# A change to a kernel

A Trainium2 kernel in raw Bass. Each change is traced through the code before it is run; then its result is given, and at the end why.

## The inputs

The reference program's inputs, by name, type and shape:

~~~text
L0_attn_a_hidden_states: float32 [2, 512, 512]
L0_attn_a_q_codes: int32 [512, 4096]
L0_attn_a_q_scales: float32 [4, 4096]
L0_attn_a_k_codes: int32 [512, 1024]
L0_attn_a_k_scales: float32 [4, 1024]
L0_attn_a_v_codes: int32 [512, 1024]
L0_attn_a_v_scales: float32 [4, 1024]
L0_attn_a_o_codes: int32 [4096, 512]
L0_attn_a_o_scales: float32 [32, 512]
L0_attn_b_Wq: float32 [512, 512]
L0_attn_b_Wk: float32 [512, 128]
L0_attn_b_Wv: float32 [512, 128]
L0_attn_b_Wo: float32 [512, 512]
L0_ffn_gate_w: float32 [8, 512]
L0_ffn_lora_A: float32 [8, 64, 512]
L0_ffn_lora_B: float32 [8, 512, 64]
~~~

## The kernel

This version passes the check below. Parts that the changes do not touch are left out, as marked.

~~~python
from contextlib import ExitStack
import numpy as np
import concourse.bass as bass
from concourse import mybir
F32 = mybir.dt.float32
F16 = mybir.dt.float16
BF16 = mybir.dt.bfloat16
I32 = mybir.dt.int32
U32 = mybir.dt.uint32
ALU = mybir.AluOpType
ACT = mybir.ActivationFunctionType
AX = mybir.AxisListType.X
P = 128
B, S, D = 2, 512, 512
TOK = B * S
NT = TOK // P
ST = S // P
KT = D // P
EPS = 1e-5
A_HEADS, KV_HEADS, A_HD = 32, 8, 128
GROUP = A_HEADS // KV_HEADS
B_HEADS, B_HD = 32, 16
B_ST = 4 * B_HD
B_VD = B_HD + 1
# ... lines 25 to 27 left out
PROJ_DN = 2.0 ** -18
PROJ_DN_B = 2.0 ** -15
P_UP = 2.0 ** 15
MASKED = -1e30
S_OFF = [0, P, 3 * P, 6 * P]
TRI = 10 * P
S_BANK = [(0, 0), (1, 0), (0, P), (2, 0)]
S_ORDER = (0, 2, 1, 3)
S_PLACE = {0: 0, 2: 1, 1: 2, 3: 3}
BANK_PLACES = ((0, 2), (2, 3), (3, 4))
P_BLOCKS = 20
P_STEP = 6
# ... lines 40 to 62 stand in the diff
CTX_BANK = 5
B_PT_BANK = [[3, 4, 7], [3, 6, 7]]
LOTS = (("lora_a", "gate", "lora_b"), ("b_q", "b_kv", "b_o"))
WEIGHTS = LOTS[0] + LOTS[1]
W_COLS = {"lora_a": KT * EXPERTS * RANK, "lora_b": KT * D, "b_q": KT * D, "b_kv": KT * 2 * KV_HEADS * B_HD,
# ... lines 68 to 70 left out
def ring_bank(kind, k):
    return RING_BANKS[RING.index((kind, k)) % 4]
def ring_holder(kind, k, first=False, tail=False):
    i = RING.index((kind, k)) - 4
    while True:
# ... lines 76 to 83 stand in the diff
def t_bank(unit):
    return (2, 7)[unit % 2]
def build(nc, t_in, out):
    ctx = ExitStack()
    with ctx:
# ... lines 89 to 92 left out
        bank = [ctx.enter_context(nc.psum_tensor(f"bank{i}", [P, 512], F32)) for i in range(8)]
# ... lines 94 to 118 left out
        assert sum(W_COLS[n] for n in LOTS[1]) == 2 * P_BLOCKS * P
        p_row = bw_hi[:].rearrange("p (i c n) -> p i c n", i=2, n=P)
# ... lines 121 to 127 left out
        c_score = sb("c_score", [P, 2], F32)
# ... lines 129 to 133 left out
        smax = sb("smax", [P, 2, ST], F32)
        shift = sb("shift", [P, 2, ST], F32)
        rsum = sb("rsum", [P, 2, ST], F32)
        rden = sb("rden", [P, 2, ST], F32)
        prob = sb("prob", [P, 2, TRI], F32)
        a_ctx = ExitStack()
        def sa(name, shape, dt):
            return a_ctx.enter_context(nc.sbuf_tensor(name, shape, dt))
        ocode = sa("ocode", [P, GROUP, D], I32)
        ocode_f = ocode[:].bitcast(F32)
        oscale = sa("oscale", [P, GROUP, D], F32)
        kvcode = sa("kvcode", [P, 2, KT, P], I32)
        kvcode_f = kvcode[:].bitcast(F32)
        kvscale = sa("kvscale", [P, 2, KT, P], F32)
        qcode = sa("qcode", [P, KT, 512], I32)
        qcode_f = qcode[:].bitcast(F32)
        qscale = sa("qscale", [P, KT, 512], F32)
        cos_a = sa("cos_a", [P, S], F32)
        sin_a = sa("sin_a", [P, S], F32)
        scn = sa("scn", [P, sum(QUANT_COLS.values())], F32)
        wq_hi = sa("wq_hi", [P, KT, 512], F16)
# ... lines 155 to 162 stand in the diff
        q_hi = arena[:, 0:2048].bitcast(F16).rearrange("p (s n) -> p s n", s=8)
        q_lo = arena[:, 2048:4096].bitcast(F16).rearrange("p (s n) -> p s n", s=8)
        ctx_hi = arena[:, 4096:6144].bitcast(F16).rearrange("p (s n) -> p s n", s=8)
        ctx_lo = arena[:, 6144:8192].bitcast(F16).rearrange("p (s n) -> p s n", s=8)
        k_hi = arena[:, 8192:8704].bitcast(F16).rearrange("p (s n) -> p s n", s=B)
        k_lo = arena[:, 8704:9216].bitcast(F16).rearrange("p (s n) -> p s n", s=B)
        v_hi = arena[:, 9216:9728].bitcast(F16).rearrange("p (s n) -> p s n", s=B)
        v_lo = arena[:, 9728:10240].bitcast(F16).rearrange("p (s n) -> p s n", s=B)
# ... lines 171 to 207 left out
        k_stack = staged("k_stack", [P, 2, KV_HEADS * B_ST], F16)
        stage.close()
# ... lines 210 to 215 stand in the diff
        d_const, d_scale, d_scr, d_out = (sem(n) for n in ("d_const", "d_scale", "d_scr", "d_out"))
        d_x = [sem(f"d_x{b}") for b in range(B)]
# ... lines 218 to 224 left out
        d_code = {n: sem(f"d_code_{n}") for n in ("q", "kv", "o")}
        d_wscale = {n: sem(f"d_wscale_{n}") for n in ("q", "kv", "o")}
        wfull_done, w_first = sem("wfull_done"), sem("w_first")
        whi, w32_done, q_code, kv_code, o_code = (sem(n) for n in ("whi", "w32_done", "q_code", "kv_code", "o_code"))
        q_w, kv_w, o_w = sem("q_w"), sem("kv_w"), sem("o_w")
        proj_ps, proj_read, rot_ready, rothi_done, rot_done, vhi_done = (sem(n) for n in (
            "proj_ps", "proj_read", "rot_ready", "rothi_done", "rot_done", "vhi_done"))
        s_ps, smax_done, shift_done, exp_done, rsum_down, rden_done, phi_done, plo_done = (sem(n) for n in (
            "s_ps", "smax_done", "shift_done", "exp_done", "rsum_down", "rden_done", "phi_done", "plo_done"))
        d_turned = [sem(f"d_turned{i}") for i in range(2)]
        ctx_ps, ctxhi_done, ctx_done, o_ps, o_added = (sem(n) for n in (
            "ctx_ps", "ctxhi_done", "ctx_done", "o_ps", "o_added"))
# ... lines 237 to 305 left out
        def _(pool):
# ... lines 307 to 318 left out
            def dequant(n, code, scale, hi, lo):
                pool.tensor_tensor(hi, code, scale, ALU.mult).then_inc(whi, 1)
                pool.tensor_tensor(code, code, scale, ALU.mult).then_inc(w32_done, 1)
                pool.wait_ge(whi, n + 1)
                pool.wait_ge(w32_done, n + 1)
                return pool.tensor_tensor(lo, code, hi, ALU.subtract)
            def deq_kv(j, i, n):
                pool.wait_ge(kv_code, j + 1)
# ... lines 327 to 366 stand in the diff
            ln_rsqrt(0, ST + 1)
            deq_q(0, 0, 1)
            ln_rsqrt(0, ST + 2)
# ... lines 370 to 379 stand in the diff
                pool.partition_all_reduce(pow_w[:, c], amax_w[:, c], P, bass.bass_isa.ReduceOp.max
                                          ).then_inc(redw[lot], 1)
            def w_low(n, part, parts):
                pool.wait_ge(whi_done, WEIGHTS.index(n) + 1)
                w = W_COLS[n] // parts
                c = slice(part * w, (part + 1) * w)
                pool.tensor_tensor(w_lo[n][:, c], raw[n][:, c], w_hi[n][:, c], ALU.subtract).then_inc(wlo_done, 1)
# ... lines 387 to 456 left out
        def _(act):
# ... lines 458 to 462 left out
            def codes(j, code, code_f, loaded, count, done):
                act.wait_ge(loaded, count)
                act.activation(code_f[:].rearrange("p a b -> p (a b)") if len(code_f.shape) == 3 else
                               code_f[:].rearrange("p i a b -> p (i a b)"),
                               code[:].rearrange("p a b -> p (a b)") if len(code.shape) == 3 else
                               code[:].rearrange("p i a b -> p (i a b)"), ACT.Copy, bias=-8.0).then_inc(done, 1)
# ... lines 469 to 473 left out
            codes(0, qcode, qcode_f, d_code["q"], 16, q_code)
# ... lines 475 to 527 stand in the diff
                if last:
                    for n in LOTS[0]:
                        act.dma_start(raw[n], t_in[n]).then_inc(d_raw[0], 16)
                    return
                for n in ("q", "kv"):
                    load_codes(act, n, j + 1)
                    load_scales(act, n, j + 1)
            def next_o(j, last):
                act.wait_ge(o_w, 4 * j + 4)
                if last:
                    for n in LOTS[1]:
                        act.dma_start(raw[n], t_in[n]).then_inc(d_raw[1], 16)
                    return
# ... lines 541 to 582 stand in the diff
                act.activation(raw[n], raw[n], ACT.Copy, scale=inv_w[:, i:i + 1]).then_inc(w_scaled, 1)
            def w_high(n):
                act.wait_ge(w_scaled, WEIGHTS.index(n) + 1)
                act.activation(w_hi[n][:], raw[n], ACT.Copy).then_inc(whi_done, 1)
# ... lines 587 to 683 left out
        def _(pe):
# ... lines 685 to 687 left out
                return pe.matmul(out_ap, a_lo, b_hi, start=False, stop=(stop and k == n - 1))
# ... lines 689 to 697 stand in the diff
# ... lines 698 to 704 left out
            def ring_wait(j, kind, k, first=False, tail=False):
# ... lines 706 to 728 stand in the diff
                        c0 = (b * ST + t) * P
                        for g in range(KT):
                            mm = three(o_ap[:, t * P:(t + 1) * P], xt_hi[:, g, c0:c0 + P], xt_lo[:, g, c0:c0 + P],
                                       wkv_hi[:, 1, g], wkv_lo[:, 1, g], g, KT)
                else:
                    for g in range(KT):
                        hd = slice(s % GROUP * P, (s % GROUP + 1) * P)
                        a_hi, a_lo = ((wkv_hi[:, 0, g], wkv_lo[:, 0, g]) if kind == "k" else
                                      (wq_hi[:, g, hd], wq_lo[:, g, hd]))
                        mm = three(o_ap[:], a_hi, a_lo, xt_hi[:, g, cols], xt_lo[:, g, cols], g, KT)
# ... lines 739 to 752 stand in the diff
                    pe.matmul(o_ap, q_hi[:, s, qs], k_lo[:, b, 0:w], start=False, stop=False)
                    pe.matmul(o_ap, q_lo[:, s, qs], k_hi[:, b, 0:w], start=False, stop=False)
# ... lines 755 to 770 stand in the diff
                    vs = slice(kt * P, (kt + 1) * P)
                    pe.matmul(o_ap, v_hi[:, b, vs], hi, start=(kt == 0), stop=False)
# ... lines 773 to 817 stand in the diff
                    pe.wait_ge(mt_done, m - 1)
                bk = bank[MT_BANK[m % 2]]
# ... lines 820 to 988 left out
        def _(dve):
# ... lines 990 to 1007 left out
            def ln_stats(c, t):
                i = 3 * (NT * c + t)
                dve.bn_stats(bn[:, t], x[:, t]).then_inc(ln_stat, 1)
                dve.wait_ge(ln_stat, i + 1)
                dve.bn_aggr(mv[:, t], bn[:, t]).then_inc(ln_stat, 1)
                dve.wait_ge(ln_stat, i + 2)
                dve.tensor_scalar(mv[:, t, 1:2], mv[:, t, 1:2], EPS, None, ALU.add).then_inc(ln_stat, 1)
# ... lines 1015 to 1041 left out
            ln_norm(0, 0)
# ... lines 1043 to 1055 stand in the diff
                    ln_norm(0, t + 2)
# ... lines 1057 to 1070 left out
            dve.tensor_tensor(c_score[:, 0:1], pow_q[:, 0:1], pow_q[:, 1:2], ALU.mult).then_inc(chain, 1)
# ... lines 1072 to 1074 left out
            dve.tensor_scalar(c_score[:, 1:2], c_score[:, 0:1], -k_a, None, ALU.mult).then_inc(chain, 1)
# ... lines 1076 to 1094 stand in the diff
                    for c in range(c0, c1):
                        i = S_ORDER[c]
                        o = S_BANK[i][1]
                        dve.tensor_reduce(smax[:, i2, c:c + 1], bank[bk][:, o:o + (i + 1) * P], AX,
                                          ALU.max).then_inc(own, 1)
            def pt_low(count, piece, hi_done, done, scale, hi, lo, banks):
# ... lines 1101 to 1103 left out
                dve.scalar_tensor_tensor(out=lo[:, c], in0=bank[banks[piece]][:, 0:w], scalar=scale, in1=hi[:, c],
                                         op0=ALU.mult, op1=ALU.subtract).then_inc(done, 1)
# ... lines 1106 to 1137 stand in the diff
                dve.tensor_reduce(amax_w[:, i:i + 1], raw[n], AX, ALU.max,
                                  apply_absolute_value=True).then_inc(amaxw_done[i // 3], 1)
            def w_factors(lot):
                power_of_two(pow_w, inv_w, slice(3 * lot, 3 * lot + 3), redw[lot], invw_done[lot])
                p = {n: pow_w[:, i:i + 1] for i, n in enumerate(WEIGHTS)}
                if lot == 0:
                    dve.tensor_tensor(c_ffn[:], p["lora_a"], p["lora_b"], ALU.mult).then_inc(chain, 1)
                    dve.tensor_scalar(c_gate[:], p["gate"], 1.0 / (X_UP * W_UP), None, ALU.mult).then_inc(chain, 1)
                    dve.wait_ge(chain, 10)
                    dve.tensor_scalar(c_ffn[:], c_ffn[:], 1.0 / (32.0 * W_UP), None, ALU.mult).then_inc(chain, 1)
                    return
                k_b = float(B_HD ** -0.5) / 1024.0
                dve.tensor_tensor(c_score_b[:, 0:1], p["b_q"], p["b_kv"], ALU.mult).then_inc(chain, 1)
                dve.tensor_tensor(c_out_b[:], p["b_kv"], p["b_o"], ALU.mult).then_inc(chain, 1)
                dve.wait_ge(chain, 13)
                dve.tensor_scalar(c_out_b[:], c_out_b[:], 1.0 / (32.0 * W_UP), None, ALU.mult).then_inc(chain, 1)
# ... lines 1154 to 1221 stand in the diff
                steps[0] += 1
# ... lines 1223 to 1225 left out
            def gate_choice(ph, h):
                ts = slice(h * HALF, (h + 1) * HALF)
# ... lines 1228 to 1231 left out
                for t in tiles:
                    last = dve.max(top[:, t], lg[:, t])
# ... lines 1234 to 1404 left out
    theta, factor, hi, lo, ctx_len = 500000.0, 32.0, 4.0, 1.0, 1024
    idx = np.arange(0, B_HD, 2, dtype=np.float32) / np.float32(B_HD)
# ... lines 1407 to 1433 left out
    lora_a, lora_b = a["L0_ffn_lora_A"], a["L0_ffn_lora_B"]
# ... lines 1435 to 1440 left out
        "lora_a": tiles(lora_a.reshape(EXPERTS * RANK, D).T),
        "lora_b": tiles(lora_b.transpose(0, 2, 1).reshape(EXPERTS * RANK, D)),
        "b_q": tiles(a["L0_attn_b_Wq"]), "b_o": tiles(a["L0_attn_b_Wo"]),
        "b_kv": tiles(np.concatenate([a["L0_attn_b_Wk"], a["L0_attn_b_Wv"]], axis=1)),
        "gate": tiles(a["L0_ffn_gate_w"].T),
# ... lines 1446 to 1455 left out
~~~

## The check

Each version is built for the chip and then run in the instruction-level simulator with its race detector on. The run must end, and the outputs must be finite and agree with the reference within bounds. A version can fail by a data race, a semaphore race, a deadlock, NaN or inf, wrong values, a read of memory that it has not written, or a refusal by the build. The simulator fills memory that was never written with NaN and refuses most reads of bytes that still belong to an earlier tile.

## Change 1, to the kernel above

~~~diff
--- before.py
+++ after.py
@@ -40,23 +40,29 @@
 HI_AT = [15, 10, 5, 0]
 LO_AT = [4, 3, 2, 1]
 LO_STEP = 5
-PROJ = [("k", 0), ("q", 0), ("q", 1), ("q", 2), ("q", 3), ("v", 0), ("k", 1), ("q", 4), ("q", 5), ("q", 6), ("q", 7),
-        ("v", 1)]
-V_AT = [PROJ.index(("v", b)) for b in range(B)]
+A_ORDER = (3, 0, 2, 1)
+A_TILE = {3: 0, 0: 1, 2: 2, 1: 3}
+A_BANK = {0: (2, 0), 2: (2, P), 1: (3, 0)}
+SUMS_AT = 2 * P
+PROJ = [("k", 0), ("q", 0), ("q", 1), ("q", 2), ("q", 3), ("v", 0), ("k", 1), ("q", 4), ("q", 5), ("v", 1), ("q", 6),
+        ("q", 7)]
+PROJ_AT = {name: i for i, name in enumerate(PROJ)}
+V_AT = [PROJ_AT["v", b] for b in range(B)]
 ROT_AT = [i for i, (n, _) in enumerate(PROJ) if n != "v"]
-HEAD = 3
-UNIT_PROJ = {0: (3,), 1: (4,), 2: (5, 6, 7), 3: (8, 9), 4: (10,), 5: (11,)}
-UNIT_BEFORE = {0: (4, 5), 1: (6, 7)}
-UNIT_OUT = {6: (0, 1), 7: (2, 3)}
-RING_BANKS = (3, 4, 6, 7)
-RING = [("p", 0), ("p", 1), ("p", 2)]
-for _s in range(8):
-    RING += [("p", _i) for _i in UNIT_PROJ.get(_s, ())] + [("b", _t) for _t in UNIT_BEFORE.get(_s, ())]
-    RING += [("o", _t) for _t in UNIT_OUT.get(_s, ())]
-assert len(RING) % 4 == 0 and len(RING) == 20
-CTX_A = 5
+ROT_OF = {idx: u for u, idx in enumerate(ROT_AT)}
+RING_BANKS = (4, 5, 6, 7)
+RING = [("k", 0), ("q", 0),
+        ("cc", 6), ("q", 1), ("q", 2), ("oo", 3),
+        ("cc", 7), ("q", 3), ("v", 0),
+        ("c", 0), ("k", 1), ("oo", 4),
+        ("c", 1), ("q", 4), ("oo", 5), ("oo", 6),
+        ("c", 2), ("q", 5), ("oo", 7), ("v", 1),
+        ("c", 3), ("q", 6), ("q", 7),
+        ("c", 4), ("o", 0), ("o", 1),
+        ("c", 5), ("o", 2)]
+assert len(RING) == 28
 T_OFF = {0: 0, 1: S, 3: S + 3 * P, 2: 2 * S}
-LN_BANK = [(0, 1), (4, 3), (3, 4), (3, 4)]
+LN_BANK = [(0, 1), (2, 3), (3, 4), (3, 4)]
 HALF = NT // 2
 GATE_BANK = [5, 7]
 MT_BANK = [2, 0]
@@ -76,8 +82,8 @@
         back = 1 if i < 0 else 0
         if first and back:
             return None
-        held = RING[i % 20]
-        if (first and held[0] == "b") or (tail and not back and held[0] != "b"):
+        held = RING[i % 28]
+        if (first and held[0] in ("cc", "oo")) or (tail and not back and held[0] not in ("cc", "oo")):
             i -= 4
             continue
         return held[0], held[1], back
@@ -155,8 +161,8 @@
         wq_lo = sa("wq_lo", [P, KT, 512], F16)
         wkv_hi = sa("wkv_hi", [P, 2, KT, P], F16)
         wkv_lo = sa("wkv_lo", [P, 2, KT, P], F16)
-        wo_hi = sa("wo_hi", [P, GROUP, D], F16)
-        wo_lo = sa("wo_lo", [P, GROUP, D], F16)
+        wo_hi = sa("wo_hi", [P, 2, GROUP, D], F16)
+        wo_lo = sa("wo_lo", [P, 2, GROUP, D], F16)
         rt1 = sa("rt1", [P, 2, S], F32)
         rt2 = sa("rt2", [P, 2, S], F32)
         arena = sa("arena", [P, 10 * 1024], F32)
@@ -210,6 +216,11 @@
         ptb_hi = sb("ptb_hi", [P, 2, TRI], F16)
         ptb_lo = sb("ptb_lo", [P, 2, TRI], F16)
         ptb_32 = sb("ptb_32", [P, 2, TRI - 2 * S], F32)
+        def a_bank(i, s):
+            return (s % 2, 0) if i == 3 else A_BANK[i]
+        def turned_back(i, s):
+            pr = bank[s % 2][:] if i == 3 else prob[:, s % 2, S_OFF[i]:S_OFF[i] + (i + 1) * P]
+            return pr.rearrange("p (c n) -> p c n", n=P)[:, ::-1]
         def heads_v(v, t):
             return v[:, t].rearrange("p (h d) -> p h d", d=B_VD)[:, :, 0:B_HD]
         scr = {n: nc.dram_tensor(f"scales_{n}", (P * QUANT_COLS[n],), F32).ap() for n in QUANT}
@@ -327,40 +338,62 @@
                 pool.wait_ge(d_wscale["kv"], 32 * j + 32)
                 flat = lambda a: a[:, i].rearrange("p g n -> p (g n)")
                 dequant(n, flat(kvcode_f), flat(kvscale), flat(wkv_hi), flat(wkv_lo)).then_inc(kv_w, 1)
-            def deq_q(j, g, n):
+            def deq_q(j, h, n):
                 pool.wait_ge(q_code, j + 1)
                 pool.wait_ge(d_wscale["q"], 16 * j + 16)
-                dequant(n, qcode_f[:, g], qscale[:, g], wq_hi[:, g], wq_lo[:, g]).then_inc(q_w, 1)
-            def deq_o(j, g, n):
+                c = slice(h * P, (h + 1) * P)
+                dequant(n, qcode_f[:, :, c], qscale[:, :, c], wq_hi[:, :, c], wq_lo[:, :, c]).then_inc(q_w, 1)
+            def deq_o(j, half, g, n):
                 pool.wait_ge(o_code, j + 1)
                 pool.wait_ge(d_wscale["o"], 16 * j + 16)
-                dequant(n, ocode_f[:, g], oscale[:, g], wo_hi[:, g], wo_lo[:, g]).then_inc(o_w, 1)
-            def rope_add(j, u, idx):
-                pool.wait_ge(proj_read, 12 * j + idx + 1)
+                dequant(n, ocode_f[:, g], oscale[:, g], wo_hi[:, half, g], wo_lo[:, half, g]).then_inc(o_w, 1)
+            def rope_add(j, name):
+                u = ROT_OF[PROJ_AT[name]]
+                pool.wait_ge(proj_read, 12 * j + PROJ_AT[name] + 1)
                 pool.tensor_tensor(rt1[:, u % 2], rt1[:, u % 2], rt2[:, u % 2], ALU.add).then_inc(rot_ready, 1)
-            def rope_lo(j, u, dst, src):
+            def rope_lo(j, name):
+                u = ROT_OF[PROJ_AT[name]]
+                kind, i = name
+                hi, lo = (k_hi, k_lo) if kind == "k" else (q_hi, q_lo)
                 pool.wait_ge(rothi_done, 10 * j + u + 1)
-                pool.tensor_tensor(dst, rt1[:, u % 2], src, ALU.subtract).then_inc(rot_done, 1)
-            rot_dst = [(k_lo[:, i], k_hi[:, i]) if n == "k" else (q_lo[:, i], q_hi[:, i])
-                       for n, i in PROJ if n != "v"]
-            def group(j, first, last):
+                pool.tensor_tensor(lo[:, i], rt1[:, u % 2], hi[:, i], ALU.subtract).then_inc(rot_done, 1)
+            def group(j, half, last):
                 n0 = 10 * j + FIRST
-                for u in range(3):
-                    rope_add(j, u, ROT_AT[u])
-                    rope_lo(j, u, *rot_dst[u])
-                for u, between in ((3, ()), (4, ()), (5, (0,)), (6, (1,)), (7, (2,)), (8, (3,)), (9, ())):
-                    rope_add(j, u, ROT_AT[u])
-                    if u == 5 and not first:
-                        pool.wait_ge(o_ps, NT * j)
-                    for g in between:
-                        deq_o(j, g, n0 + g)
-                    rope_lo(j, u, *rot_dst[u])
+                rope_add(j, ("k", 0))
+                rope_add(j, ("q", 0))
+                rope_lo(j, ("k", 0))
+                rope_lo(j, ("q", 0))
+                rope_add(j, ("q", 1))
+                deq_o(j, half, 0, n0)
+                rope_lo(j, ("q", 1))
+                rope_add(j, ("q", 2))
+                deq_o(j, half, 1, n0 + 1)
+                rope_lo(j, ("q", 2))
+                rope_add(j, ("q", 3))
+                deq_o(j, half, 2, n0 + 2)
+                rope_lo(j, ("q", 3))
+                rope_add(j, ("k", 1))
+                deq_o(j, half, 3, n0 + 3)
+                rope_lo(j, ("k", 1))
+                rope_add(j, ("q", 4))
                 if not last:
-                    for g in range(KT):
-                        deq_q(j + 1, g, n0 + 4 + g)
-                    pool.wait_ge(proj_ps, 12 * j + 12)
-                    for i in range(2):
-                        deq_kv(j + 1, i, n0 + 8 + i)
+                    deq_kv(j + 1, 0, n0 + 4)
+                rope_lo(j, ("q", 4))
+                rope_add(j, ("q", 5))
+                if not last:
+                    deq_q(j + 1, 0, n0 + 5)
+                rope_lo(j, ("q", 5))
+                rope_add(j, ("q", 6))
+                if not last:
+                    deq_q(j + 1, 1, n0 + 6)
+                rope_lo(j, ("q", 6))
+                rope_add(j, ("q", 7))
+                if not last:
+                    deq_q(j + 1, 2, n0 + 7)
+                rope_lo(j, ("q", 7))
+                if not last:
+                    deq_q(j + 1, 3, n0 + 8)
+                    deq_kv(j + 1, 1, n0 + 9)
             FIRST = 4
             deq_kv(0, 0, 0)
             ln_rsqrt(0, ST)
@@ -370,10 +403,11 @@
             ln_rsqrt(0, ST + 3)
             deq_q(0, 1, 2)
             deq_kv(0, 1, 3)
-            group(0, True, False)
-            with pool.Fori(1, KV_HEADS - 1) as j:
-                group(j, False, False)
-            group(KV_HEADS - 1, False, True)
+            group(0, 0, False)
+            with pool.Fori(0, KV_HEADS // 2 - 1) as i:
+                group(2 * i + 1, 1, False)
+                group(2 * i + 2, 0, False)
+            group(KV_HEADS - 1, 1, True)
             def largest(lot):
                 c = slice(lot * 3, lot * 3 + 3)
                 pool.wait_ge(amaxw_done[lot], 3)
@@ -475,53 +509,53 @@
             for t in range(1, NT):
                 ln_hi(0, t)
             codes(0, ocode, ocode_f, d_code["o"], 16, o_code)
-            rot_hi = [k_hi[:, i] if n == "k" else q_hi[:, i] for n, i in PROJ if n != "v"]
-            def rope_hi(j, u):
+            def rope_hi(j, name):
+                u = ROT_OF[PROJ_AT[name]]
+                kind, i = name
                 act.wait_ge(rot_ready, 10 * j + u + 1)
-                act.activation(rot_hi[u], rt1[:, u % 2], ACT.Copy).then_inc(rothi_done, 1)
+                act.activation((k_hi if kind == "k" else q_hi)[:, i], rt1[:, u % 2], ACT.Copy).then_inc(rothi_done, 1)
             def v_high(j, b):
                 act.wait_ge(proj_ps, 12 * j + V_AT[b] + 1)
-                act.activation(v_hi[:, b], bank[ring_bank("p", V_AT[b])][:], ACT.Copy, scale=PROJ_DN
+                act.activation(v_hi[:, b], bank[ring_bank("v", b)][:], ACT.Copy, scale=PROJ_DN
                                ).then_inc(vhi_done, 1)
-            def a_shifts(n, i2, bk):
-                c0, c1 = BANK_PLACES[bk]
-                act.wait_ge(smax_done, 4 * n + c1)
-                act.activation(shift[:, i2, c0:c1], smax[:, i2, c0:c1], ACT.Copy, scale=c_score[:, 1:2]
+            def a_exps(j, s):
+                n = 8 * j + s
+                act.wait_ge(smax_done, 4 * n + 4)
+                act.activation(shift[:, s % 2], smax[:, s % 2], ACT.Copy, scale=c_score[:, 1:2]
                                ).then_inc(shift_done, 1)
-            def exps(n, i2, score, ready, done, sums=None):
+                act.wait_ge(shift_done, n + 1)
+                for c, i in enumerate(A_ORDER):
+                    bk, o = a_bank(i, s)
+                    w = (i + 1) * P
+                    sc = bank[bk][:, o:o + w]
+                    pr = sc if i == 3 else prob[:, s % 2, S_OFF[i]:S_OFF[i] + w]
+                    act.activation(pr, sc, ACT.Exp, bias=shift[:, s % 2, c:c + 1], scale=c_score[:, 0:1],
+                                   accum_out=bank[3][:, SUMS_AT + c:SUMS_AT + c + 1]).then_inc(exp_done, 1)
+            def exps(n, i2, score, ready, done):
                 for i in S_ORDER:
                     bk, o = S_BANK[i]
                     w = (i + 1) * P
                     c = S_PLACE[i]
                     if i != 2:
-                        if sums is not None:
-                            a_shifts(n, i2, bk)
                         act.wait_ge(ready, 3 * n + bk + 1)
                     act.activation(prob[:, i2, S_OFF[i]:S_OFF[i] + w], bank[bk][:, o:o + w], ACT.Exp,
-                                   bias=shift[:, i2, c:c + 1], scale=score[:, 0:1],
-                                   accum_out=None if sums is None else sums[:, i2, c:c + 1]).then_inc(done, 1)
+                                   bias=shift[:, i2, c:c + 1], scale=score[:, 0:1]).then_inc(done, 1)
             def pt_high(base, piece, ps, done, scale, pt, banks):
                 w = S if piece < 2 else 2 * P
                 act.wait_ge(ps, base + piece + 1)
                 act.activation(pt[:, piece * S:piece * S + w], bank[banks[piece]][:, 0:w], ACT.Copy,
                                scale=scale).then_inc(done, 1)
-            def probs_high(j, s, first):
+            def probs_high(j, s, first=False):
                 act.wait_ge(rden_done, 8 * j + s + 1)
                 if not (first and s < 2):
                     act.wait_ge(d_turned[s % 2], 64 * j + 16 * (s // 2))
-                for i in S_ORDER:
-                    c = S_PLACE[i]
-                    pr = prob[:, s % 2, S_OFF[i]:S_OFF[i] + (i + 1) * P].rearrange("p (c n) -> p c n", n=P)
-                    act.activation(p_row[:, s % 2, HI_AT[i]:HI_AT[i] + P_STEP * i + 1:P_STEP], pr[:, ::-1], ACT.Copy,
-                                   scale=rden[:, s % 2, c:c + 1]).then_inc(phi_done, 1)
-            def ctx_high(j, s):
+                for c, i in enumerate(A_ORDER):
+                    act.activation(p_row[:, s % 2, HI_AT[i]:HI_AT[i] + P_STEP * i + 1:P_STEP], turned_back(i, s),
+                                   ACT.Copy, scale=rden[:, s % 2, c:c + 1]).then_inc(phi_done, 1)
+            def ctx_high(j, kind, s):
                 act.wait_ge(ctx_ps, 8 * j + s + 1)
-                act.activation(ctx_hi[:, s], bank[CTX_A][:], ACT.Copy, scale=1.0 / P_UP).then_inc(ctxhi_done, 1)
-            def evict(j, idx):
-                if PROJ[idx][0] == "v":
-                    v_high(j, PROJ[idx][1])
-                else:
-                    rope_hi(j, ROT_AT.index(idx))
+                act.activation(ctx_hi[:, s], bank[ring_bank(kind, s)][:], ACT.Copy, scale=1.0 / P_UP
+                               ).then_inc(ctxhi_done, 1)
             def next_kv_q(j, last):
                 act.wait_ge(kv_w, 2 * j + 2)
                 act.wait_ge(q_w, 4 * j + 4)
@@ -541,42 +575,58 @@
                 load_codes(act, "o", j + 1)
                 load_scales(act, "o", j + 1)
             def group(j, first, last):
-                for idx in range(2):
-                    evict(j, idx)
-                if not first:
-                    ctx_high(j - 1, 6)
-                evict(j, 2)
-                if not first:
-                    ctx_high(j - 1, 7)
-                for s in range(8):
-                    if s == 1:
-                        next_kv_q(j, last)
-                    if s == 5:
-                        next_o(j, last)
-                    exps(8 * j + s, s % 2, c_score, shift_done, exp_done, rsum)
-                    if s == 0:
-                        evict(j, 3)
-                        if not first:
-                            codes(j, ocode, ocode_f, d_code["o"], 16 * j + 16, o_code)
-                    if s == 2:
-                        evict(j, 5)
-                    if s == 5:
-                        ctx_high(j, 3)
-                    probs_high(j, s, first)
-                    for idx in {1: (4,), 2: (6, 7), 3: (8, 9), 4: (10,), 5: (11,)}.get(s, ()):
-                        evict(j, idx)
-                    if s >= 2 and s != 5:
-                        ctx_high(j, s - 2)
-                    if s == 3 and not last:
-                        codes(j, qcode, qcode_f, d_code["q"], 16 * (j + 1) + 16, q_code)
-                    if s == 4 and not last:
-                        codes(j, kvcode, kvcode_f, d_code["kv"], 32 * (j + 1) + 32, kv_code)
+                rope_hi(j, ("k", 0))
+                rope_hi(j, ("q", 0))
+                a_exps(j, 0)
+                if not first:
+                    ctx_high(j - 1, "cc", 6)
+                probs_high(j, 0, first)
+                rope_hi(j, ("q", 1))
+                next_kv_q(j, last)
+                a_exps(j, 1)
+                if not first:
+                    ctx_high(j - 1, "cc", 7)
+                rope_hi(j, ("q", 2))
+                probs_high(j, 1, first)
+                v_high(j, 0)
+                rope_hi(j, ("q", 3))
+                a_exps(j, 2)
+                ctx_high(j, "c", 0)
+                probs_high(j, 2)
+                if not last:
+                    codes(j, kvcode, kvcode_f, d_code["kv"], 32 * (j + 1) + 32, kv_code)
+                rope_hi(j, ("k", 1))
+                a_exps(j, 3)
+                ctx_high(j, "c", 1)
+                probs_high(j, 3)
+                rope_hi(j, ("q", 4))
+                if not last:
+                    codes(j, qcode, qcode_f, d_code["q"], 16 * (j + 1) + 16, q_code)
+                next_o(j, last)
+                a_exps(j, 4)
+                ctx_high(j, "c", 2)
+                probs_high(j, 4)
+                v_high(j, 1)
+                rope_hi(j, ("q", 5))
+                a_exps(j, 5)
+                ctx_high(j, "c", 3)
+                probs_high(j, 5)
+                rope_hi(j, ("q", 6))
+                a_exps(j, 6)
+                ctx_high(j, "c", 4)
+                probs_high(j, 6)
+                rope_hi(j, ("q", 7))
+                if not last:
+                    codes(j, ocode, ocode_f, d_code["o"], 16 * (j + 1) + 16, o_code)
+                a_exps(j, 7)
+                ctx_high(j, "c", 5)
+                probs_high(j, 7)
             group(0, True, False)
             with act.Fori(1, KV_HEADS - 1) as j:
                 group(j, False, False)
             group(KV_HEADS - 1, False, True)
-            ctx_high(KV_HEADS - 1, 6)
-            ctx_high(KV_HEADS - 1, 7)
+            ctx_high(KV_HEADS - 1, "cc", 6)
+            ctx_high(KV_HEADS - 1, "cc", 7)
             def w_scale(n):
                 i = WEIGHTS.index(n)
                 act.wait_ge(invw_done[i // 3], 1)
@@ -689,9 +739,7 @@
             def ln_t(c, t):
                 i = NT * c + t
                 pe.wait_ge(xn_ready, i + 1)
-                if c == 1 and t < 2:
-                    pe.wait_ge(o_added, NT * KV_HEADS - 2 * (1 - t))
-                elif i >= 2:
+                if i >= 2:
                     pe.wait_ge(xt_done, i - 1)
                 for k in range(KT):
                     mm = pe.transpose(bank[LN_BANK[c][t % 2]][:, k * P:(k + 1) * P],
@@ -706,23 +754,26 @@
                 held = ring_holder(kind, k, first, tail)
                 if held is None:
                     return
-                group_of = j - held[2]
-                if held[0] == "p":
-                    pe.wait_ge(proj_read, 12 * group_of + held[1] + 1)
+                name, i, back = held
+                group_of = j - back - (name in ("cc", "oo"))
+                if name in ("c", "cc"):
+                    pe.wait_ge(ctx_done, 8 * group_of + i + 1)
+                elif name in ("o", "oo"):
+                    pe.wait_ge(o_added, NT * group_of + i + 1)
                 else:
-                    pe.wait_ge(o_added, NT * (group_of - (held[0] == "b")) + held[1] + 1)
-            def project(j, idx, first):
-                kind, s = PROJ[idx]
-                o_ap = bank[ring_bank("p", idx)]
-                ring_wait(j, "p", idx, first)
+                    pe.wait_ge(proj_read, 12 * group_of + PROJ_AT[name, i] + 1)
+            def project(j, kind, s, first):
+                o_ap = bank[ring_bank(kind, s)]
+                ring_wait(j, kind, s, first)
                 b = s if kind != "q" else s // GROUP
                 cols = slice(b * S, (b + 1) * S)
-                if idx == 0:
+                if (kind, s) == ("k", 0):
                     pe.wait_ge(kv_w, 2 * j + 1)
-                if idx == V_AT[0]:
+                if (kind, s) == ("v", 0):
                     pe.wait_ge(kv_w, 2 * j + 2)
-                if idx == 1:
-                    pe.wait_ge(q_w, 4 * j + 4)
+                if kind == "q" and b == 0:
+                    pe.wait_ge(q_w, 4 * j + (4 if first else s + 1))
+                if (kind, s) == ("q", 0) and first:
                     pe.wait_ge(xt_done, NT)
                 if kind == "v":
                     for t in range(ST):
@@ -739,14 +790,21 @@
                 mm.then_inc(proj_ps, 1)
             def scores(j, s, first):
                 b = s // GROUP
+                n = 8 * j + s
+                if s == 0:
+                    pe.wait_ge(rot_done, 10 * j + ROT_OF[PROJ_AT["k", 0]] + 1)
                 if s == 4:
-                    pe.wait_ge(rot_done, 10 * j + ROT_AT.index(PROJ.index(("k", 1))) + 1)
-                pe.wait_ge(rot_done, 10 * j + ROT_AT.index(PROJ.index(("q", s))) + 1)
-                for i in S_ORDER:
-                    bk, o = S_BANK[i]
+                    pe.wait_ge(rot_done, 10 * j + ROT_OF[PROJ_AT["k", 1]] + 1)
+                pe.wait_ge(rot_done, 10 * j + ROT_OF[PROJ_AT["q", s]] + 1)
+                for i in A_ORDER:
+                    bk, o = a_bank(i, s)
                     w = (i + 1) * P
-                    if i != 2 and not (first and s == 0):
-                        pe.wait_ge(exp_done, 4 * (8 * j + s - 1) + bk + 2)
+                    if i == 3 and not (first and s < 2):
+                        pe.wait_ge(plo_done, 4 * (n - 2) + 1)
+                    if i == 0 and not (first and s == 0):
+                        pe.wait_ge(exp_done, 4 * (n - 1) + 3)
+                    if i == 1 and not (first and s == 0):
+                        pe.wait_ge(rsum_down, n)
                     o_ap = bank[bk][:, o:o + w]
                     qs = slice(i * P, (i + 1) * P)
                     pe.matmul(o_ap, q_hi[:, s, qs], k_hi[:, b, 0:w], start=True, stop=False)
@@ -755,16 +813,16 @@
                     mm = pe.matmul(bank[bk][:, o + w - P:o + w], ident_b[:], mask_b[:], start=False, stop=True)
                     if i != 0:
                         mm.then_inc(s_ps, 1)
-            def a_pv(j, s):
+            def a_pv(j, kind, s, ring_j, first=False, tail=False):
                 b = s // GROUP
                 if s % GROUP == 0:
                     pe.wait_ge(proj_read, 12 * j + V_AT[b] + 1)
-                if not (isinstance(j, int) and j == 0 and s == 0):
-                    pe.wait_ge(ctx_done, 8 * j + s)
+                ring_wait(ring_j, kind, s, first, tail)
                 pe.wait_ge(d_turned[s % 2], 64 * j + 16 * (s // 2) + 16)
+                o_bank = bank[ring_bank(kind, s)]
                 for kt in range(ST):
                     n = ST - kt
-                    o_ap = bank[CTX_A][:, kt * P:S]
+                    o_ap = o_bank[:, kt * P:S]
                     hi_at, lo_at = 15 - LO_STEP * kt, ST - kt
                     hi = p_turned[:, s % 2, hi_at:hi_at + n]
                     lo = p_turned[:, s % 2, lo_at:lo_at + LO_STEP * (n - 1) + 1:LO_STEP]
@@ -773,45 +831,69 @@
                     pe.matmul(o_ap, v_hi[:, b, vs], lo, start=False, stop=False)
                     mm = pe.matmul(o_ap, v_lo[:, b, vs], hi, start=False, stop=(kt == ST - 1))
                 mm.then_inc(ctx_ps, 1)
-            def a_out(j, t, kind, ring_j, tail=False):
+            def a_out(j, half, kind, t, ring_j, first=False, tail=False):
                 b = t // ST
-                ring_wait(ring_j, kind, t, tail=tail)
+                ring_wait(ring_j, kind, t, first, tail)
                 if t == 0:
                     pe.wait_ge(o_w, 4 * j + 4)
                 pe.wait_ge(ctx_done, 8 * j + GROUP * (b + 1))
                 ts = slice((t % ST) * P, (t % ST + 1) * P)
                 for hh in range(GROUP):
                     mm = three(bank[ring_bank(kind, t)][:], ctx_hi[:, b * GROUP + hh, ts],
-                               ctx_lo[:, b * GROUP + hh, ts], wo_hi[:, hh], wo_lo[:, hh], hh, GROUP)
+                               ctx_lo[:, b * GROUP + hh, ts], wo_hi[:, half, hh], wo_lo[:, half, hh], hh, GROUP)
                 mm.then_inc(o_ps, 1)
-            def group(j, first):
-                project(j, 0, first)
-                project(j, 1, first)
-                if not first:
-                    a_pv(j - 1, 6)
-                project(j, 2, first)
-                if not first:
-                    a_pv(j - 1, 7)
-                for s in range(8):
-                    scores(j, s, first)
-                    if s == 5:
-                        a_pv(j, 3)
-                    for idx in UNIT_PROJ.get(s, ()):
-                        project(j, idx, first)
-                    if not first:
-                        for t in UNIT_BEFORE.get(s, ()):
-                            a_out(j - 1, t, "b", j)
-                    for t in UNIT_OUT.get(s, ()):
-                        a_out(j, t, "o", j)
-                    if s >= 2 and s != 5:
-                        a_pv(j, s - 2)
-            group(0, True)
-            with pe.Fori(1, KV_HEADS) as j:
-                group(j, False)
-            a_pv(KV_HEADS - 1, 6)
-            a_pv(KV_HEADS - 1, 7)
-            for t in range(ST, NT):
-                a_out(KV_HEADS - 1, t, "b", KV_HEADS, tail=True)
+            def group(j, half, first):
+                project(j, "k", 0, first)
+                project(j, "q", 0, first)
+                scores(j, 0, first)
+                if not first:
+                    a_pv(j - 1, "cc", 6, j)
+                project(j, "q", 1, first)
+                project(j, "q", 2, first)
+                if not first:
+                    a_out(j - 1, 1 - half, "oo", 3, j)
+                scores(j, 1, first)
+                if not first:
+                    a_pv(j - 1, "cc", 7, j)
+                project(j, "q", 3, first)
+                project(j, "v", 0, first)
+                scores(j, 2, first)
+                a_pv(j, "c", 0, j, first)
+                project(j, "k", 1, first)
+                if not first:
+                    a_out(j - 1, 1 - half, "oo", 4, j)
+                scores(j, 3, first)
+                a_pv(j, "c", 1, j, first)
+                project(j, "q", 4, first)
+                if not first:
+                    a_out(j - 1, 1 - half, "oo", 5, j)
+                    a_out(j - 1, 1 - half, "oo", 6, j)
+                scores(j, 4, first)
+                a_pv(j, "c", 2, j, first)
+                project(j, "q", 5, first)
+                if not first:
+                    a_out(j - 1, 1 - half, "oo", 7, j)
+                project(j, "v", 1, first)
+                scores(j, 5, first)
+                a_pv(j, "c", 3, j, first)
+                project(j, "q", 6, first)
+                project(j, "q", 7, first)
+                scores(j, 6, first)
+                a_pv(j, "c", 4, j, first)
+                a_out(j, half, "o", 0, j, first)
+                a_out(j, half, "o", 1, j, first)
+                scores(j, 7, first)
+                a_pv(j, "c", 5, j, first)
+                a_out(j, half, "o", 2, j, first)
+            group(0, 0, True)
+            with pe.Fori(0, KV_HEADS // 2 - 1) as i:
+                group(2 * i + 1, 1, False)
+                group(2 * i + 2, 0, False)
+            group(KV_HEADS - 1, 1, False)
+            a_pv(KV_HEADS - 1, "cc", 6, KV_HEADS, tail=True)
+            a_pv(KV_HEADS - 1, "cc", 7, KV_HEADS, tail=True)
+            for t in range(ST - 1, NT):
+                a_out(KV_HEADS - 1, 1, "oo", t, KV_HEADS, tail=True)
             def turn(m, src, ready, count):
                 pe.wait_ge(ready, count)
                 if m >= 2:
@@ -1043,13 +1125,13 @@
             ln_norm(0, 1)
             ln_stats(0, ST - 1)
             def first_q(i):
-                g = 2 + i
+                c = slice((2 + i) * P, (3 + i) * P)
                 dve.wait_ge(q_code, 1)
                 dve.wait_ge(d_wscale["q"], 16)
-                dve.tensor_tensor(wq_hi[:, g], qcode_f[:, g], qscale[:, g], ALU.mult).then_inc(w_first, 1)
-                dve.tensor_tensor(qcode_f[:, g], qcode_f[:, g], qscale[:, g], ALU.mult).then_inc(w_first, 1)
+                dve.tensor_tensor(wq_hi[:, :, c], qcode_f[:, :, c], qscale[:, :, c], ALU.mult).then_inc(w_first, 1)
+                dve.tensor_tensor(qcode_f[:, :, c], qcode_f[:, :, c], qscale[:, :, c], ALU.mult).then_inc(w_first, 1)
                 dve.wait_ge(w_first, 2 * i + 2)
-                dve.tensor_tensor(wq_lo[:, g], qcode_f[:, g], wq_hi[:, g], ALU.subtract).then_inc(q_w, 1)
+                dve.tensor_tensor(wq_lo[:, :, c], qcode_f[:, :, c], wq_hi[:, :, c], ALU.subtract).then_inc(q_w, 1)
             for t in range(ST):
                 ln_lo(0, t)
                 if t + 2 < ST:
@@ -1076,19 +1158,29 @@
             dve.tensor_scalar(c_out[:], c_out[:], 1.0 / (4.0 * W_UP), None, ALU.mult).then_inc(chain, 1)
             dve.wait_ge(chain, 7)
             dve.tensor_scalar(c_score[:, 0:1], c_score[:, 0:1], k_a, None, ALU.mult).then_inc(chain, 1)
-            def rope(j, u, idx):
+            def rope(j, name):
+                idx = PROJ_AT[name]
+                u = ROT_OF[idx]
                 dve.wait_ge(proj_ps, 12 * j + idx + 1)
                 if u >= 2:
                     dve.wait_ge(rot_done, 10 * j + u - 1)
                 h = P // 2
-                ps = bank[ring_bank("p", idx)]
+                ps = bank[ring_bank(*name)]
                 dve.tensor_tensor(rt2[0:h, u % 2], ps[h:P], sin_a[h:P], ALU.mult)
                 dve.tensor_tensor(rt2[h:P, u % 2], ps[0:h], sin_a[0:h], ALU.mult)
                 dve.tensor_tensor(rt1[:, u % 2], ps[:], cos_a[:], ALU.mult).then_inc(proj_read, 1)
             def v_low(j, b):
                 dve.wait_ge(vhi_done, 2 * j + b + 1)
-                dve.scalar_tensor_tensor(out=v_lo[:, b], in0=bank[ring_bank("p", V_AT[b])][:], scalar=PROJ_DN,
+                dve.scalar_tensor_tensor(out=v_lo[:, b], in0=bank[ring_bank("v", b)][:], scalar=PROJ_DN,
                                          in1=v_hi[:, b], op0=ALU.mult, op1=ALU.subtract).then_inc(proj_read, 1)
+            def a_max(j, s):
+                n = 8 * j + s
+                for c, i in enumerate(A_ORDER):
+                    bk, o = a_bank(i, s)
+                    if i != 2:
+                        dve.wait_ge(s_ps, 3 * n + {3: 1, 0: 2, 1: 3}[i])
+                    dve.tensor_reduce(smax[:, s % 2, c:c + 1], bank[bk][:, o:o + (i + 1) * P], AX,
+                                      ALU.max).then_inc(smax_done, 1)
             def row_max(n, i2, ps, own):
                 for bk, (c0, c1) in enumerate(BANK_PLACES):
                     dve.wait_ge(ps, 3 * n + bk + 1)
@@ -1106,32 +1198,29 @@
             def row_factors(j, s):
                 n = 8 * j + s
                 dve.wait_ge(exp_done, 4 * n + 4)
-                dve.tensor_scalar(rsum[:, s % 2], rsum[:, s % 2], 1.0 / P_UP, None, ALU.mult).then_inc(rsum_down, 1)
+                dve.tensor_scalar(rsum[:, s % 2], bank[3][:, SUMS_AT:SUMS_AT + ST], 1.0 / P_UP, None, ALU.mult
+                                  ).then_inc(rsum_down, 1)
                 dve.wait_ge(rsum_down, n + 1)
                 dve.reciprocal(rden[:, s % 2], rsum[:, s % 2]).then_inc(rden_done, 1)
             def probs_low(j, s):
                 n = 8 * j + s
-                for c, i in enumerate(S_ORDER):
+                for c, i in enumerate(A_ORDER):
                     dve.wait_ge(phi_done, 4 * n + c + 1)
-                    pr = prob[:, s % 2, S_OFF[i]:S_OFF[i] + (i + 1) * P].rearrange("p (c n) -> p c n", n=P)
                     dve.scalar_tensor_tensor(out=p_row[:, s % 2, LO_AT[i]:LO_AT[i] + P_STEP * i + 1:P_STEP],
-                                             in0=pr[:, ::-1], scalar=rden[:, s % 2, c:c + 1],
+                                             in0=turned_back(i, s), scalar=rden[:, s % 2, c:c + 1],
                                              in1=p_row[:, s % 2, HI_AT[i]:HI_AT[i] + P_STEP * i + 1:P_STEP],
                                              op0=ALU.mult, op1=ALU.subtract).then_inc(plo_done, 1)
-            def ctx_low(j, s):
+            def ctx_low(j, kind, s):
                 dve.wait_ge(ctxhi_done, 8 * j + s + 1)
-                dve.scalar_tensor_tensor(out=ctx_lo[:, s], in0=bank[CTX_A][:], scalar=1.0 / P_UP, in1=ctx_hi[:, s],
-                                         op0=ALU.mult, op1=ALU.subtract).then_inc(ctx_done, 1)
-            def o_add(j, t):
+                dve.scalar_tensor_tensor(out=ctx_lo[:, s], in0=bank[ring_bank(kind, s)][:], scalar=1.0 / P_UP,
+                                         in1=ctx_hi[:, s], op0=ALU.mult, op1=ALU.subtract).then_inc(ctx_done, 1)
+            def o_add(j, kind, t, last=False):
                 dve.wait_ge(o_ps, NT * j + t + 1)
-                kind = "o" if t < ST else "b"
                 dve.scalar_tensor_tensor(out=x[:, t], in0=bank[ring_bank(kind, t)][:], scalar=c_out[:, 0:1],
                                          in1=x[:, t], op0=ALU.mult, op1=ALU.add).then_inc(o_added, 1)
-            def read(j, idx):
-                if PROJ[idx][0] == "v":
-                    v_low(j, PROJ[idx][1])
-                else:
-                    rope(j, ROT_AT.index(idx), idx)
+                if last:
+                    dve.wait_ge(o_added, NT * j + t + 1)
+                    ln_stats(1, t)
             def w_largest(n):
                 i = WEIGHTS.index(n)
                 dve.wait_ge(d_raw[i // 3], 48)
@@ -1154,68 +1243,83 @@
                 dve.tensor_scalar(c_score_b[:, 1:2], c_score_b[:, 0:1], -k_b, None, ALU.mult).then_inc(chain, 1)
                 dve.wait_ge(chain, 15)
                 dve.tensor_scalar(c_score_b[:, 0:1], c_score_b[:, 0:1], k_b, None, ALU.mult).then_inc(chain, 1)
-            def o_add_stats(j, t, last):
-                o_add(j, t)
+            def group(j, first, last):
+                rope(j, ("k", 0))
+                rope(j, ("q", 0))
+                a_max(j, 0)
+                rope(j, ("q", 1))
+                if not first:
+                    ctx_low(j - 1, "cc", 6)
+                row_factors(j, 0)
+                probs_low(j, 0)
+                rope(j, ("q", 2))
+                if not first:
+                    o_add(j - 1, "oo", 3)
+                a_max(j, 1)
+                if not first:
+                    ctx_low(j - 1, "cc", 7)
+                rope(j, ("q", 3))
+                row_factors(j, 1)
+                probs_low(j, 1)
+                v_low(j, 0)
+                a_max(j, 2)
+                ctx_low(j, "c", 0)
+                rope(j, ("k", 1))
+                row_factors(j, 2)
+                probs_low(j, 2)
+                if not first:
+                    o_add(j - 1, "oo", 4)
+                a_max(j, 3)
+                ctx_low(j, "c", 1)
+                rope(j, ("q", 4))
+                row_factors(j, 3)
+                probs_low(j, 3)
+                if not first:
+                    o_add(j - 1, "oo", 5)
+                    o_add(j - 1, "oo", 6)
                 if last:
-                    dve.wait_ge(o_added, NT * j + t + 1)
-                    ln_stats(1, t)
-            def group(j, first, last):
-                read(j, 0)
-                read(j, 1)
-                if not first:
-                    ctx_low(j - 1, 6)
-                read(j, 2)
-                if not first:
-                    ctx_low(j - 1, 7)
-                for s in range(8):
-                    row_max(8 * j + s, s % 2, s_ps, smax_done)
-                    if s in (0, 1):
-                        read(j, UNIT_PROJ[s][0])
-                    if s in (3, 4):
-                        read(j, UNIT_PROJ[s][0])
-                    if s in UNIT_OUT:
-                        o_add_stats(j, UNIT_OUT[s][0], last)
-                    row_factors(j, s)
-                    if s in UNIT_BEFORE and not first:
-                        o_add(j - 1, UNIT_BEFORE[s][0])
-                    if s == 2:
-                        read(j, 5)
-                        read(j, 6)
-                    if s == 3:
-                        read(j, 9)
-                    if s == 5:
-                        ctx_low(j, 3)
-                    if s == 6:
-                        o_add_stats(j, UNIT_OUT[s][1], last)
-                    probs_low(j, s)
-                    if s in UNIT_BEFORE and not first:
-                        o_add(j - 1, UNIT_BEFORE[s][1])
-                    if s == 2:
-                        read(j, 7)
-                    if s == 5:
-                        read(j, 11)
-                    if s == 7:
-                        o_add_stats(j, UNIT_OUT[s][1], last)
-                    if s >= 2 and s != 5:
-                        ctx_low(j, s - 2)
-                    if last and s == 3:
-                        w_largest("lora_a")
-                        w_largest("gate")
-                    if last and s == 4:
-                        w_largest("lora_b")
-                    if last and s == 5:
-                        w_factors(0)
+                    w_largest("lora_a")
+                    w_largest("gate")
+                a_max(j, 4)
+                ctx_low(j, "c", 2)
+                rope(j, ("q", 5))
+                row_factors(j, 4)
+                probs_low(j, 4)
+                if not first:
+                    o_add(j - 1, "oo", 7)
+                v_low(j, 1)
+                if last:
+                    w_largest("lora_b")
+                a_max(j, 5)
+                ctx_low(j, "c", 3)
+                rope(j, ("q", 6))
+                row_factors(j, 5)
+                probs_low(j, 5)
+                rope(j, ("q", 7))
+                if last:
+                    w_factors(0)
+                a_max(j, 6)
+                ctx_low(j, "c", 4)
+                o_add(j, "o", 0, last)
+                row_factors(j, 6)
+                probs_low(j, 6)
+                o_add(j, "o", 1, last)
+                a_max(j, 7)
+                ctx_low(j, "c", 5)
+                row_factors(j, 7)
+                probs_low(j, 7)
+                o_add(j, "o", 2, last)
             group(0, True, False)
             with dve.Fori(1, KV_HEADS - 1) as j:
                 group(j, False, False)
             group(KV_HEADS - 1, False, True)
-            ctx_low(KV_HEADS - 1, 6)
-            ctx_low(KV_HEADS - 1, 7)
-            for t in range(ST, NT):
+            ctx_low(KV_HEADS - 1, "cc", 6)
+            ctx_low(KV_HEADS - 1, "cc", 7)
+            for t in range(ST - 1, NT):
                 if t == NT - 2:
                     ln_norm(1, 0)
                     ln_norm(1, 1)
-                o_add_stats(KV_HEADS - 1, t, True)
+                o_add(KV_HEADS - 1, "oo", t, True)
             steps = [0]
             def step(ins):
                 ins.then_inc(gate_step, 1)
~~~

### Trace

1. Hunks in order.
 - Constants: `A_ORDER`, `A_BANK`, `SUMS_AT`, a new `PROJ` order (v1 now ninth index), `RING` of 28 over banks 4 to 7, and `LN_BANK[1]` = (2, 3).
 - `ring_holder`: modulo 28; skip rules for "cc"/"oo".
 - `wo_hi`/`wo_lo`: a second half, +4 KiB each per partition.
 - `a_bank`, `turned_back`: row block 3 stays in PSUM bank s % 2.
 - Pool: `deq_q` by head columns, `deq_o` with a half, `group` re-sequenced, Fori over pairs.
 - ACT: `a_exps` with in-place exp and sums in bank 3; `group` re-sequenced.
 - PE: `ln_t` loses its `o_added` wait; new ring waits, score waits and group order.
 - DVE: `first_q` by columns, `a_max`, sums read from bank 3; `group` re-sequenced, with `w_largest` and `w_factors` moved.

2. Ring. PE issues k0, q0, cc6, q1, q2, oo3, cc7, q3, v0, c0, k1, oo4, c1, q4, oo5, oo6, c2, q5, oo7, v1, c3, q6, q7, c4, o0, o1, c5, o2, exactly `RING`. Trips: k0 of j holds index 24, o0 of j-1, so it waits `o_added` 8(j-1)+1. c0 (index 9) holds oo3 with back 0, so group j-1 and `o_added` 8(j-1)+4. In the first group, c0 skips oo3 and takes q0. In the tail, oo3 skips q0 and reaches o1 with back 1, group 7; oo5 skips k1 and takes cc7, `ctx_done` 64. Each matches its bank's previous user.

3. Score banks. Are blocks 0 and 2 in bank 2 read while PE still writes there? `s_ps` rises after blocks 3, 2 and 1, and `a_max` waits 3n+2 before block 0, so bank 2 is finished. The start of block 2 clears only bits, and block 0's group is already complete. Widths: 128 + 384 fills bank 2; 256 plus four sums fits bank 3.

4. Reuse. Block 3 of unit n waits `plo_done` 4(n-2)+1, the last reader of its bank. Block 0 waits `exp_done` 4(n-1)+3, covering blocks 3, 0, 2. Block 1 waits `rsum_down` n, and DVE increments that only after reading bank 3's sums behind `exp_done` 4(n-1)+4. ACT writes sums only after `smax_done` 4n+4. DVE takes one PSUM input in `probs_low`; the Trainium skill's PSUM page allows one tensor input from PSUM and 4-byte writes by ACT, and both hold.

5. `ln_t` without `o_added`: banks 2 and 3 are outside the ring. `xn_ready` for c = 1 presumably comes from `ln_norm`, whose body is left out; `ln_norm(1, 0)` stands on DVE behind `row_factors` of unit 63, which has waited for all exps.

6. Dequantised weights. `deq_q(j+1, 0)` follows `rope_add` of q5, so q0 and q4 are projected; heads 1 and 2 follow q6 and q7 in the same way. `deq_kv(j+1, 0)` follows q4, after k1. Counts n0 to n0+9 run in order, ten a group. `wo` halves follow the parity of j: group 1 uses half 1 and reads half 0 for group 0's remaining output. Group j+2 writes that half again only after its own projections, which PE issues after oo7 of j. The removed `o_ps` wait is replaced by this.

7. Space: `wo` grows 8 KiB; the overlay and total are left out, so nothing is concluded.

8. Cross-engine order in a middle group, around q7. ACT: `a_exps(j, 5)`, `ctx_high` c3, `probs_high` 5, `rope_hi` q6, `a_exps(j, 6)`, `ctx_high` c4, `probs_high` 6, `rope_hi` q7. DVE: `rope` q7, `a_max(j, 6)`, and so on. Pool: `rope_add` q7, `rope_lo` q7. DVE's `a_max(j, 6)` needs only scores 6, that is q6's `rot_done`, so ACT proceeds to `rope_hi` q7, Pool completes, and scores 7 follow. No cycle appears here.

9. The last group adds work on DVE: after `rope(j, ("q", 7))` comes `if last: w_factors(0)`, and only then `a_max(j, 6)`. What does `w_factors(0)` need? It calls `power_of_two(pow_w, inv_w, ..., redw[lot], invw_done[lot])`. The body is left out, yet `redw[lot]` is passed where a ready semaphore belongs, and `pow_w` is produced by Pool's `partition_all_reduce(pow_w[:, c], ...).then_inc(redw[lot], 1)`.

10. When does Pool reach that? `largest` is defined after `group(KV_HEADS - 1, 1, True)` has been emitted, so its instructions stand behind the whole last group on Pool's queue, including `rope_lo(j, ("q", 7))`. That one waits `rothi_done` 10·7 + 9 + 1 = 80. The eightieth increment is ACT's `rope_hi(j, ("q", 7))`.

11. ACT issues that after `a_exps(7, 6)`, which first does `act.wait_ge(smax_done, 4 * n + 4)` with n = 62, value 252. Before unit 62 DVE has made 62 × 4 = 248 increments. The missing four are `a_max(7, 6)`, behind `w_factors(0)` in DVE's own stream.

12. So DVE waits for `redw[0]`, Pool waits for `rothi_done` 80 (it stands at 79), ACT waits for `smax_done` 252 (it stands at 248), and DVE alone can supply that. Could some other place raise `redw[0]` earlier? The only printed increment is in `largest`, which also waits `amaxw_done[0]` 3, satisfied earlier by `w_largest`. In the earlier order, q7 was read at s == 4 and evicted on ACT at s == 4, before `w_factors(0)` closed unit 5; Pool could then finish. Moving q7's `rope_hi` behind `a_exps` 6 created the loop.

13. Remaining: in the tail, cc6, cc7 and oo3 to oo7 match on PE, ACT and DVE; `ln_stats` runs t = 0 to 7 in order. Nothing earlier stalls on the printed lines.

14. Forecast: seven groups run, and the last stops around unit 6, a circular wait certain on every schedule provided `power_of_two` waits on the semaphore it is given. The overlay of the larger `wo` is a lesser, unseen risk. Deadlock is expected.

Verdict before the run: it deadlocks (chance of passing: 4 in 100).

### Result

The version deadlocked.

~~~text
DeadlockException: Deadlock detected!
simulate(): machine quiescent with 39 timeline(s) still parked — deadlock:
  core 0 I-1925: parked on SemWait { wait: SyncWait { sync_type: semaphore, id: 152, ant_name: Some("smax_done"), wait_mode: sem_ge_imm, wait_value: Some(252), wait_reg: None }, receive_overhead_ns: 8 }
  core 0 I-260: parked on SemWait { wait: SyncWait { sync_type: semaphore, id: 158, ant_name: Some("plo_done"), wait_mode: sem_ge_imm, wait_value: Some(252), wait_reg: None }, receive_overhead_ns: 0 }
  core 0 I-5226: parked on SemWait { wait: SyncWait { sync_type: semaphore, id: 149, ant_name: Some("rot_done"), wait_mode: sem_ge_imm, wait_value: Some(80), wait_reg: None }, receive_overhead_ns: 12 }
  core 0 I-872: parked on SemWait { wait: SyncWait { sync_type: semaphore, id: 148, ant_name: Some("rothi_done"), wait_mode: sem_ge_imm, wait_value: Some(80), wait_reg: None }, receive_overhead_ns: 35 }
[cut]
~~~

## Trying a fix

Steps 9 to 12 found the loop: `smax_done` 252 is ACT's wait in unit 62, `rothi_done` 80 Pool's; the cut message omits DVE's. `w_factors(0)` must follow `row_factors(j, 6)` too, because `probs_high(j, 6)`, before ACT's q7 `rope_hi`, waits `rden_done` 63.

~~~diff
--- before.py
+++ after.py
@@ -1297,6 +1297,4 @@
                 probs_low(j, 5)
                 rope(j, ("q", 7))
-                if last:
-                    w_factors(0)
                 a_max(j, 6)
                 ctx_low(j, "c", 4)
@@ -1304,4 +1302,6 @@
                 row_factors(j, 6)
                 probs_low(j, 6)
+                if last:
+                    w_factors(0)
                 o_add(j, "o", 1, last)
                 a_max(j, 7)
~~~

By then DVE has given ACT the maxima and factors of unit 6, so ACT reaches q7's `rope_hi`, Pool ends its group and can raise `redw[0]`. DVE's own order of `chain` counts is likely unchanged, and no instruction is added. The tail, banks 2 and 3 in `LN_BANK` and the overlay behind the larger `wo` were never reached; a fault hidden there is the main risk. Chance of passing: 77 in 100.

The patched version passed the check.

The run confirms that moving `w_factors(0)` alone breaks the loop in the simulator; the patched version was not run on a chip. The fault is cured, not quieted, and the change stays whole. It gives up running lot 0's factors before `a_max(j, 6)`. By the printed waits, a place directly before `probs_low(j, 6)`, already behind `row_factors(j, 6)`, would also break the loop; it was not run. The order of `chain` counts and the overlay rested on left-out lines.

## Why change 1 failed

The rule, from the code: an engine's stream may not block on a result that can only come after a later instruction of the same stream. Before the change, q7's read and eviction stood in unit 4 on DVE and ACT, ahead of `w_factors(0)` at the end of unit 5. A chip would hang too: engines meet only through semaphores, and the Trainium skill's page on debugging hangs lists unsatisfiable waits as a cause.

The trace in hindsight. Steps 9 to 12 decided it, and their counts recount correctly. Step 8 is false in "needs only scores 6, that is q6's `rot_done`": those scores also wait for `plo_done` 4(n-2)+1, `exp_done` 4(n-1)+3 and `rsum_down` n. Step 6 is false in "ten a group" for the last group, which makes only the four `deq_o` calls. Step 9 rested on the unseen body of `power_of_two`; the patched version, which moves only this call, supports its guess. Step 5 rested on the left-out `ln_norm` body; step 7, without the memory overlay, concluded nothing. The patched version keeps the larger `wo` buffers and the shorter `ln_t` wait, so both doubts are settled for this check only. The trace named no second certain fault, and the patched version shows none under this check.

To carry over. When a re-sequencing delays one engine's step past a wait on another engine, follow every call kept at its old place, especially under `if last:`, back through the full queue of the engine that feeds it.
